# A change to a kernel

A Trainium2 kernel in raw Bass. Each change is traced through the code before it is run; then its result is given, and at the end why.

## The inputs

The reference program's inputs, by name, type and shape:

~~~text
L0_attn_x: float32 [32, 256, 128]
L0_attn_Wq: float32 [128, 128]
L0_attn_bq: float32 [128]
L0_attn_Wk: float32 [128, 128]
L0_attn_bk: float32 [128]
L0_attn_Wv: float32 [128, 128]
L0_attn_bv: float32 [128]
L0_attn_Wo: float32 [128, 128]
L0_attn_bo: float32 [128]
L0_attn_prior_lambda: float32 []
L0_ffn_gate_w: float32 [12, 128]
L0_ffn_expert_bias: float32 [12]
L0_ffn_w1: float32 [8, 256, 128]
L0_ffn_w2: float32 [8, 128, 256]
~~~

## The kernel

This version passes the check below. Parts that the changes do not touch are left out, as marked.

~~~python
from contextlib import ExitStack
import concourse.bass as bass
from concourse import mybir
F32 = mybir.dt.float32
F32R = mybir.dt.float32r
BF16 = mybir.dt.bfloat16
I32 = mybir.dt.int32
ALU = mybir.AluOpType
ACT = mybir.ActivationFunctionType
AX = mybir.AxisListType
P = 128
def wait(eng, sem, value):
# ... lines 13 to 21 left out
def build(nc, x, wq, bq, wk, bk, wv, bv, wo, bo, lam, gate, ebias, w1, w2, ident, tri, prior, out, reach):
    N, D = x.shape
    E = gate.shape[1]
    FE = w1.shape[1] // 256
    L = prior.shape[0]
# ... lines 27 to 34 left out
    SEG = ((4, 12), (0, 4), (16, 24), (40, 24), (0, 28), (28, 20), (48, 10), (58, 6))
    DENSE = (1, 7)
# ... lines 37 to 39 left out
    XB, YB = 16, 16
    TS = max(n for _, n in SEG)
    GS = 256
# ... lines 43 to 64 left out
    ROUTED = [q for q in range(NSEG) if q not in DENSE]
    NTH = {q: i for i, q in enumerate(ROUTED)}
    CAP = {q: groups[2] if q in (5, 6) else groups[q] for q in ROUTED}
    tiles = [n for _, n in SEG]
    chunks = [(n + 3) // 4 for n in tiles]
# ... lines 70 to 73 left out
    _, ZE = counted(ORDER, tiles)
    _, DE = counted(DENSE, [n // 2 for n in tiles])
    LB, _ = counted(DENSE, chunks)
    K0 = through(chunks)
    KB, KE = counted(ROUTED, chunks)
    H0 = through((n + 7) // 8 for n in tiles)
    OFF = [tiles[0] if q == 1 else 0 for q in range(NSEG)]
# ... lines 81 to 88 left out
    def added(b, step, q, t0, t1, each=1):
# ... lines 90 to 103 left out
    def plan(nxt):
# ... lines 105 to 113 left out
        if nxt in DENSE:
            at = {"stats": (0, 0), "moments": (0,), "rows": (3, 4), "turn": (5, 6), "gate": (6, 7), "low": (7, 8),
                  "first": (8,), "second": (9,), "weigh": (10,), "weights": (11,), "mix": (12,)}
        plans = {}
        for what, groups_at in at.items():
# ... lines 119 to 125 stand in the diff
    ROOM = {q: (CAP[q], NTH[q] % 2) for q in ROUTED}
    xg_all = {(n, i): nc.dram_tensor(f"xg{n}_{i}", (n * GS, 2 * D), BF16).ap() for n, i in sorted(set(ROOM.values()))}
    yg_all = {(n, i): nc.dram_tensor(f"yg{n}_{i}", (n * GS + 16, D), F32).ap() for n, i in sorted(set(ROOM.values()))}
    kq_kept = nc.dram_tensor("kq_kept", (P, 4, L), BF16).ap()
    PARTS = {room: {ROOM[3]: 2, ROOM[4]: 5}.get(room, 1) for room in ROOM.values()}
    xg = {q: xg_all[ROOM[q]] for q in ROUTED}
    yg = {q: yg_all[ROOM[q]] for q in ROUTED}
    with ExitStack() as ctx:
        def sb(name, shape, dt=F32):
            return ctx.enter_context(nc.sbuf_tensor(name, shape, dt))
        def sem(name):
            return ctx.enter_context(nc.semaphore(name))
# ... lines 138 to 148 left out
        tri_h = sb("tri_h", [P, P], BF16)
        ones_h = sb("ones_h", [P, P], BF16)
        zeros = sb("zeros", [P, 2 * D], BF16)
# ... lines 152 to 162 left out
        masked = sb("masked", [P, TS, E])
        eq = sb("eq", [P, TS, E])
        ranked = sb("ranked", [P, TS, E])
        first0 = sb("first0", [P, TS])
        first1 = sb("first1", [P, TS])
        top0 = sb("top0", [P, TS])
# ... lines 169 to 175 stand in the diff
        ND = max(tiles[q] for q in DENSE)
        mix = sb("mix", [P, ND, E])
        xd_hi = sb("xd_hi", [P, ND * P], BF16)
        xd_lo = sb("xd_lo", [P, ND * P], BF16)
        z0 = sb("z0", [P, TS])
        z1 = sb("z1", [P, TS])
# ... lines 182 to 185 left out
        n_shift = sb("n_shift", [P, FE])
# ... lines 187 to 192 left out
        slot_e = logits
# ... lines 194 to 228 left out
        k_op = sb("k_op", [P, 2, G, L], BF16)
# ... lines 230 to 240 left out
        banks = ctx.enter_context(nc.psum_tensor("banks", [P, 8, 512], F32))
# ... lines 242 to 244 left out
        zero_in = {k: sem(f"zero_in{k[0]}_{k[1]}") for k in xg_all}
        out_stored = sem("out_stored")
        pool_set, dve_set, pool_split, ffn_ready, tri_ready, attn_ready, attn_pool_ready = (
            sem("pool_set"), sem("dve_set"), sem("pool_split"), sem("ffn_ready"), sem("tri_ready"), sem("attn_ready"),
            sem("attn_pool_ready"))
        high_ready = sem("high_ready")
        zeros_ready = sem("zeros_ready")
        bias_ready = sem("bias_ready")
        waits_met = sem("waits_met")
        R = {n: sem(f"r_{n}") for n in (
            "stats_done aggr_done eps_added rstd_done xn_ready xn_turned xtf_ready gate_done hi_done split_done "
            "step gap_ready tanh_ready weights_ready chosen_ready ranked_done ranks_read "
            "owners_ready slots_ready zero_ready zero_added low_ready mix_ready").split()}
# ... lines 258 to 279 left out
        def _(sp):
            x_tiles = x.rearrange("(n p) d -> p n d", p=P)
            xv = x_all[:].rearrange("p (n d) -> p n d", d=D)
            def load_x(q):
# ... lines 284 to 295 stand in the diff
            sp.dma_start(gate_t[:], gate).then_inc(gate_in, 16)
# ... lines 297 to 302 stand in the diff
                sp.dma_start(wstage[:, n, :], w).then_inc(attn_in, 16)
            sp.dma_start(bias_rows[:, 0, :], bq.broadcast_to([P, D])).then_inc(attn_in, 16)
            sp.dma_start(bias_rows[:, 1, :], bk.broadcast_to([P, D])).then_inc(attn_in, 16)
            sp.dma_start(bv_b[:], bv.broadcast_to([P, D])).then_inc(attn_in, 16)
            sp.dma_start(bias_rows[:, 2, :], bo.broadcast_to([P, D])).then_inc(attn_in, 16)
            sp.dma_start(lam_b[:], lam.broadcast_to([P, 1])).then_inc(attn_in, 16)
# ... lines 309 to 317 stand in the diff
                both = min(2, groups[q] - g)
                if g == 0:
                    sp.wait_ge(scattered[NTH[q] % 2], landed(q))
                if pair >= RX // 2:
                    sp.wait_ge(C["up_done"], LAST[pair - RX // 2])
                sp.dma_start_transpose(x_cols[:, pair % (RX // 2), :, 0:both * GS],
                                       xg[q][g * GS:(g + both) * GS, :]).then_inc(cols_in[pair % (RX // 2)], 16)
            def store_y(q, g):
                m = EB[q] + g
                both = min(2, groups[q] - g)
                if g == 0:
                    used = [i for i in ROUTED if i < q and ROOM[i] == ROOM[q]]
                    wait(sp, combined, TE[used[-1]] if used else 0)
                wait(sp, C["y_ready"], GB[q] + g + both)
# ... lines 332 to 335 left out
            def store_out(q):
                t0, nt = SEG[q]
                if q in DENSE:
                    sp.wait_ge(dense_added, DE[q])
                else:
                    sp.wait_ge(combined, TE[q])
                sp.dma_start(out_tiles[:, t0:t0 + nt, :], xv[:, t0:t0 + nt, :]).then_inc(out_stored, 16)
# ... lines 343 to 356 left out
            def keep_rows(b):
                sp.wait_ge(A["kq_hi_ready"], b + 1)
                sp.wait_ge(A["kq_ready"], b + 1)
                wait(sp, kq_in[(b - 1) % 2], 96 * ((b - 1) // 2 + 1))
                for part, rows in enumerate((kq_hi, kq_lo)):
                    sp.dma_start(kq_kept[:, 2 * part:2 * part + 2, :], rows[:]).then_inc(kq_out, 16)
            def operand_row(b, i):
                if i == 0:
                    sp.wait_ge(kq_out, 32 * (b + 1))
                    wait(sp, A["shift_ready"], 2 * (b - 1))
                if i == 3:
                    wait(sp, A["st_done"], 16 * (b - 1))
                dst, which, part = ((q_in, 0, (0, 1, 0)), (k_op, 1, (0, 0, 1)))[i // 3]
                sp.dma_start(
                    dst[i % 3::4, b % 2, :, :],
                    kq_kept[:, 2 * part[i % 3] + which, :].rearrange("(g i) c -> i g c", g=G)).then_inc(kq_in[b % 2], 16)
# ... lines 373 to 397 left out
            store_out(6)
            sp.wait_ge(out_stored, 16 * (NSEG - HALF))
        U, Y, GR, GD, TF = (0, 1), (2, 3), 4, 5, 7
# ... lines 401 to 407 stand in the diff
                m = K0[q] + k
                wait(pe, R["xn_ready"], m + 1)
                wait(pe, R["xtf_ready"], m)
                t0, t1 = chunk(q, k)
                for t in range(t1 - t0):
                    mm = pe.transpose(banks[:, TF, bass.ts(t, P)], xn[:, (OFF[q] + t0 + t) % XB, :], ident_f[:])
                mm.then_inc(R["xn_turned"], 1)
            def gate_logits(q, k):
                m = K0[q] + k
                wait(pe, R["xtf_ready"], m + 1)
                if k == 0 and q not in DENSE:
                    wait(pe, R["ranks_read"], NTH[q])
                if q == 7:
                    pe.wait_ge(A["ot_ready"], NBATCH)
                t0, t1 = chunk(q, k)
                for t in range(t1 - t0):
                    mm = pe.matmul(banks[:, GD if q in DENSE else GR, bass.ts(t0 + t, E)], xt_f[:, m % 2, bass.ts(t, P)], gate_t[:],
                                   start=True, stop=True)
                mm.then_inc(R["gate_done"], 1)
            def count_ranks(q):
                nt = SEG[q][1]
# ... lines 429 to 440 stand in the diff
                    turn_tokens(q, k)
                    if k >= 1:
                        gate_logits(q, k - 1)
                if q == 0:
                    turn_tokens(1, 0)
                gate_logits(q, nk - 1)
# ... lines 447 to 465 left out
            def first_layer(n, hi, lo, e):
                for c in range(2):
# ... lines 468 to 472 left out
                    mm = pe.matmul(o, w_lo, hi, start=False, stop=True)
                mm.then_inc(C["up_done"], 1)
            def dense_up(q, g):
                n = GB[q] + g
                if g % (2 * FE) == 0:
                    pe.wait_ge(R["low_ready"], LB[q] + g // (2 * FE) + 1)
                wait(pe, C["h_ready"], n - 1)
                first_layer(n, xd_hi[:, bass.ts(g // FE, GS)], xd_lo[:, bass.ts(g // FE, GS)], g % FE * WE)
            def dense_down(q, g):
                down(q, g, g % FE * WE)
            def dense_experts(q, begun=0, nxt=None):
                for g in range(groups[q] + 2):
                    if begun <= g < groups[q]:
# ... lines 486 to 497 stand in the diff
                m = g + (EB[q] if q not in DENSE else EE[6] if q == 7 else 0)
                if g % 2 == 0:
                    wait(pe, C["y_ready"], n - 2 if g else n - 1)
                for c in range(2):
                    w = w_all[:, bass.ds(e + 512 + 2 * c * P, 2 * P)].bitcast(F32)
                    for j in range(2):
                        o = banks[:, Y[m // 2 % 2], bass.ts(2 * (m % 2) + j, P)]
                        mm = pe.matmul(o, h_f[:, n % 4, bass.ds(c * GS + j * P, P)], w, start=c == 0 and j == 0,
                                       stop=c == 1, skip_group_check=True)
                mm.then_inc(C["down_done"], 1)
# ... lines 508 to 510 left out
            def experts(q, nxt=None, b=None, held=None):
# ... lines 512 to 515 left out
                for g in range(ng + 2):
# ... lines 517 to 524 left out
                    for what, i in at.get(g, ()):
                        if what == "turn":
                            turn_tokens(nxt, i)
                        if what == "gate":
                            gate_logits(nxt, i)
                        if what == "ranks":
# ... lines 531 to 548 stand in the diff
                wait(pe, A["ot_ready"], b - 1)
                wait(pe, A["shift_ready"], 2 * b + 1 if b < NBATCH else 2 * b)
                wait(pe, A["x_added"], b - 1)
            def banks_back(q, nxt=None):
# ... lines 553 to 557 left out
            pe.wait_ge(zeros_ready, 1)
# ... lines 559 to 562 left out
            def turn_tokens_of(b):
# ... lines 564 to 566 left out
                for t in range(KT):
                    mm = pe.transpose(banks[:, MB(b), bass.ts(t, P)], a_xn[:, t, :], ident_f[:])
                mm.then_inc(A["xn_turned"], 1)
            def project(b):
                wait(pe, A["xt_ready"], b + 1)
                for which, w_hi, w_lo in ((0, wq_hi, wq_lo), (1, wk_hi, wk_lo)):
# ... lines 573 to 577 left out
                    mm = pe.matmul(o, w_lo[:], a_xt_hi[:], start=False, stop=True)
                mm.then_inc(A["kq_done"], 1)
            def values(b):
                wait(pe, A["xt_ready"], b + 1)
                wait(pe, A["shift_ready"], 2 * b - 1)
                for t in range(KT):
# ... lines 584 to 586 left out
                    mm = pe.matmul(o, a_xt_lo[:, bass.ts(t, P)], wv_hi[:], start=False, stop=True)
                mm.then_inc(A["v_done"], 1)
# ... lines 589 to 621 left out
            def prior_to_scores(b, u0):
                for u in (u0, u0 + 1):
                    for r in range(4):
                        mm = add_band(ST[u % 2], u % 8 // 4, r)
                    mm.then_inc(A["st_done"], 1)
            def prior_to_raws(rb, v0):
                for v in (v0, v0 + 1):
                    for r in range(4):
                        mm = add_band(MX[(16 * rb + v) % 3], raw_tile(v)[1], r)
                    mm.then_inc(A["raw_done"], 1)
            def weighted(b, par, w):
# ... lines 633 to 639 left out
                for j in range(J):
                    v = v_op[:, par, kt, J * k + j].rearrange("p s c -> p (s c)")[:, bass.ds(16 * gp, 32)]
                    mm = pe.matmul(banks[32 * j:32 * j + 32, PV, bass.ts(k, L)], v,
# ... lines 643 to 645 left out
            def turn_cols(b, par, gp):
                wait(pe, A["cols_ready"], 2 * b + gp + 1)
                o = banks[:, M[1], :].bitcast(BF16)
                for k in range(2):
                    for qt in range(KT):
                        mm = pe.transpose(o[:, bass.ts(2 * k + qt, P)],
                                          max_cols[:, gp, k, qt].rearrange("p j c -> p (j c)"), ident_h[:])
                mm.then_inc(A["cols_turned"], 1)
            def turn(b, par, ahead=True, main=True, behind=True, then=None, held=None):
                nxt = 1 - par
                for s in range(8):
# ... lines 657 to 686 left out
                    if s == 4:
                        if main:
                            weighted(b, par, 2)
                        if behind:
# ... lines 691 to 693 left out
                            for qt in range(KT):
                                for k in range(2):
                                    mm = pe.transpose(banks[:, M[1], bass.ts(2 * qt + k, P)],
                                                      ot_sb[:, k, bass.ts(qt, P)], ident_f[:])
                            mm.then_inc(A["ot_turned"], 1)
                    if s == 5:
                        if main:
                            weighted(b, par, 3)
                        if behind:
                            wait(pe, A["o_ready"], b)
                            for t in range(KT):
                                mm = pe.transpose(banks[:, M[1], bass.ts(t, P)], o_n[:, t, :], ident_f[:])
                            mm.then_inc(A["on_turned"], 1)
                    if s == 6:
                        if main:
                            weighted(b, par, 4)
                        if behind:
# ... lines 711 to 713 left out
                            for t in range(KT):
                                o = banks[:, M[0], bass.ts(t, P)]
                                pe.matmul(o, three_rows[:], bias_parts[:, 2, :], start=True, stop=False)
                                mm = pe.matmul(o, o_t[:, bass.ts(t, P)], wstage[:, 3, :], start=False, stop=True)
                            mm.then_inc(A["proj_done"], 1)
# ... lines 719 to 732 left out
            pe.wait_ge(attn_ready, 1)
# ... lines 734 to 749 left out
        def _(act):
            def token_cols(q, k):
                m = K0[q] + k
                wait(act, R["xn_turned"], m + 1)
                wait(act, R["gate_done"], m - 1)
                read = [d for d in DENSE if K0[d] <= m - 2 < K0[d + 1]]
                if read:
                    act.wait_ge(R["low_ready"], LB[read[0]] + m - 1 - K0[read[0]])
                t0, t1 = chunk(q, k)
                turned = banks[:, TF, 0:(t1 - t0) * P]
                if q not in DENSE:
                    act.activation(xt_f[:, m % 2, 0:(t1 - t0) * P], turned, ACT.Copy).then_inc(R["xtf_ready"], 1)
                    return
                if q == 7:
                    act.wait_ge(C["up_done"], GE[1])
                act.activation(xt_f[:, m % 2, 0:(t1 - t0) * P], turned, ACT.Copy)
                act.activation(xd_hi[:, t0 * P:t1 * P], turned, ACT.Copy).then_inc(R["xtf_ready"], 1)
# ... lines 767 to 792 left out
            def dense_experts(q, zero=(), nxt=None):
                for g in range(groups[q] + 2):
                    if g < groups[q]:
                        silu(q, g)
                    if g == 0 and q == 1:
                        weigh(1)
                    if g == 2 and q == 1:
                        for t in range(tiles[1]):
                            add_zero_expert(1, t)
# ... lines 802 to 809 stand in the diff
                if g % 2 == 0 and g + 1 < groups[q]:
                    return
                both = g % 2 + 1
# ... lines 813 to 815 left out
                act.activation(y_rows[:, first % RY:first % RY + both].rearrange("p a j d -> p (a j d)"),
                               banks[:, Y[m // 2 % 2], 0:both * GS], ACT.Copy).then_inc(C["y_ready"], both)
            def experts(q, nxt=None, zero=()):
                ng = groups[q]
                at = plan(nxt)
                for g in range(ng + 2):
# ... lines 822 to 828 left out
                    for what, i in at.get(g, ()):
                        if what == "turn":
                            token_cols(nxt, i)
                        if what == "weigh":
# ... lines 833 to 846 stand in the diff
                act.wait_ge(w1_in, 16)
                act.activation(wv4[:, :, 0:256], w1_f, ACT.Copy).then_inc(high_ready, 1)
            high_weights()
            route(0)
            def token_cols_of(b):
                wait(act, A["xn_turned"], b + 1)
                wait(act, A["v_done"], b)
                act.activation(a_xt_hi[:], banks[:, MB(b), 0:L], ACT.Copy).then_inc(A["xt_hi_ready"], 1)
# ... lines 855 to 859 left out
            def turn(b, par, ahead=True, main=True, behind=True, zero=None):
                for s in range(8):
                    if s == 2 and behind:
                        wait(act, A["pv_done"], 8 * b)
                        wait(act, A["ot_turned"], b - 1)
                        act.activation(ot_sb[:].rearrange("p k c -> p (k c)"),
                                       banks[:, PV, :], ACT.Copy).then_inc(A["ot_ready"], 1)
# ... lines 867 to 873 left out
                    if zero:
                        q, t0, t1 = zero
# ... lines 876 to 881 left out
                    if s == 5 and behind:
                        wait(act, A["on_turned"], b)
                        wait(act, A["proj_done"], b - 1)
                        act.activation(o_t[:], banks[:, M[1], 0:L], ACT.Copy).then_inc(A["o_ready2"], 1)
# ... lines 886 to 895 left out
            dense_experts(7)
        @block.gpsimd
        def _(pool):
            pool.memset(zeros[:], 0.0).then_inc(zeros_ready, 1)
            pool.memset(scan0[:], 0.0)
            pool.memset(scan1[:], 0.0)
# ... lines 902 to 912 stand in the diff
            pool.wait_ge(pool_set, 3)
            pool.memset(v_op[:, :, :, :, 0:3:2, HD:HD + 1], 1.0)
            def token_root(q, h):
                pool.wait_ge(R["aggr_done"], H0[q] + h + 1)
                half = slice(OFF[q] + 8 * h, OFF[q] + min(8 * h + 8, SEG[q][1]))
                pool.tensor_scalar(var_eps[:, half], meanvar[:, half, 1], EPS, 1.0, ALU.add,
                                   ALU.mult).then_inc(R["eps_added"], 1)
# ... lines 920 to 922 left out
            def token_root_all(q):
# ... lines 924 to 926 left out
                pool.tensor_scalar(var_eps[:, whole], meanvar[:, whole, 1], EPS, 1.0, ALU.add,
                                   ALU.mult).then_inc(R["eps_added"], nh)
# ... lines 929 to 933 left out
                    token_root(q, h)
            def pace(paced, c):
                if paced:
# ... lines 937 to 948 stand in the diff
                            xg[q], bass.IndirectOffsetOnAxis(slots[:, q % 4, c, t:t + 1], 0),
                            xs[:, NTH[q] % 2, t, :], None, bounds_check=CAP[q] * GS - 1,
                            oob_is_err=False).then_inc(scattered[NTH[q] % 2], 16)
            def gather_rows(q, t0, t1, paced=None):
# ... lines 953 to 955 left out
                wait(pool, combined, TB[q] + t1 - YB)
# ... lines 957 to 977 left out
            def root(S, b, n, ve, rs, mv):
                wait(pool, S["var_ready"], b + 1)
                alone(pool, waits_met)
                pool.tensor_scalar(ve[:], mv[:, :, 1], EPS, 1.0, ALU.add, ALU.mult).then_inc(S["rstd_step"], 1)
# ... lines 982 to 984 left out
            def norm_apply(S, b, tile0, n, mv, rs, dst):
# ... lines 986 to 991 left out
                pool.tensor_tensor(dst[:], dst[:], bc(rs[:], 2, D), ALU.mult).then_inc(S["xn_ready"], 1)
# ... lines 993 to 997 left out
            def spread(rows, q, t0, t1, b, steps, first=0):
                n = 2 * (t1 - t0)
                normed = b + (first > 5)
                for t in range(t0, t1):
                    at = [first + (2 * (t - t0) + c) * steps // n for c in range(2)]
                    if normed * 8 + 6 <= b * 8 + at[0] and normed + 3 < NBATCH:
                        batch_norm(normed + 3)
                        normed += 1
                    same = at[0] == at[1]
                    counts = [16 * b + 2 * at[0] + (1 if same else 2), 16 * b + 2 * at[1] + 2]
                    rows(q, t, t + 1, (A["st_done"], *counts))
                if normed * 8 + 6 <= b * 8 + first + steps and normed + 3 < NBATCH:
                    batch_norm(normed + 3)
# ... lines 1011 to 1019 left out
            def norm_turns(b0, b1):
                for b in range(b0, b1):
                    batch_norm(b + 3)
# ... lines 1023 to 1040 stand in the diff
            t0 = 0
            for b in range(4, 15):
                t1 = t0 + (3 if b in (6, 10) else 2)
                spread(gather_rows, 2, 2 * b - 8, 2 * b - 6, b, 4)
                spread(scatter_rows, 3, t0, t1, b, 4, 4)
                t0 = t1
# ... lines 1047 to 1050 left out
            for b in range(16, 24):
                t1 = t0 + 4 - b % 2
# ... lines 1053 to 1075 left out
        def _(dve):
# ... lines 1077 to 1094 left out
            def link(ins):
                steps[0] += 1
                ins.then_inc(R["step"], 1)
                dve.wait_ge(R["step"], steps[0])
            def token_stats(q, k):
                t0 = SEG[q][0]
                if k == 0 and q < HALF:
                    dve.wait_ge(x_in[q], 16)
                if k == 0 and q >= HALF:
                    dve.wait_ge(A["x_added"], (t0 + SEG[q][1]) // KT)
                for t in range(*chunk(q, k)):
                    i = dve.bn_stats(stats[:, OFF[q] + t, :], tile_cols(t0 + t))
                i.then_inc(R["stats_done"], 1)
            def token_moments(q, h):
                dve.wait_ge(R["stats_done"], min(K0[q] + 2 * h + 2, K0[q + 1]))
                wait(dve, R["xn_ready"], 0 if q == 1 else K0[q])
                for t in range(OFF[q] + 8 * h, OFF[q] + min(8 * h + 8, SEG[q][1])):
                    i = dve.bn_aggr(meanvar[:, t, :], stats[:, t, :])
                i.then_inc(R["aggr_done"], 1)
            def token_rows(q, k):
                dve.wait_ge(R["rstd_done"], H0[q] + k // 2 + 1)
                wait(dve, R["xn_turned"], 0 if q == 1 else K0[q] + max(0, k + 1 - XB // 4))
                for t in range(*chunk(q, k)):
                    o = OFF[q] + t
                    i = dve.tensor_scalar(xn[:, o % XB, :], tile_cols(SEG[q][0] + t), meanvar[:, o, 0:1],
                                          rstd[:, o:o + 1], ALU.subtract, ALU.mult)
                i.then_inc(R["xn_ready"], 1)
            def token_split(q, k):
                if NTH[q] >= 2:
                    dve.wait_ge(scattered[NTH[q] % 2], landed(ROUTED[NTH[q] - 2]))
                dve.wait_ge(R["xn_ready"], K0[q] + k + 1)
                t0, t1 = chunk(q, k)
                four, r0 = slice(t0, t1), (OFF[q] + t0) % XB
                dve.tensor_copy(xs[:, NTH[q] % 2, four, 0:D], xn[:, r0:r0 + t1 - t0, :]).then_inc(R["hi_done"], 1)
                dve.wait_ge(R["hi_done"], KB[q] + k + 1)
                dve.tensor_tensor(xs[:, NTH[q] % 2, four, D:2 * D], xn[:, r0:r0 + t1 - t0, :], xs[:, NTH[q] % 2, four, 0:D],
                                  ALU.subtract).then_inc(R["split_done"], 1)
# ... lines 1132 to 1146 left out
            def first_choice(q):
                best_expert(q)
                best_once(q)
# ... lines 1150 to 1155 left out
            def next_once(q):
                nt = SEG[q][1]
                link(dve.tensor_tensor(eq[:, 0:nt], masked[:, 0:nt], bc(top1[:, 0:nt], 2, E), ALU.is_equal))
                link(dve.tensor_tensor(ranked[:, 0:nt], eq[:, 0:nt], bc(rank[:], 1, nt), ALU.mult))
                link(dve.tensor_reduce(first1[:, 0:nt], ranked[:, 0:nt], AX.X, ALU.max))
                link(dve.tensor_tensor(hot1[:, 0:nt], bc(rank[:], 1, nt), bc(first1[:, 0:nt], 2, E), ALU.is_equal))
# ... lines 1162 to 1169 stand in the diff
            def weights(q):
                nt = SEG[q][1]
                dve.wait_ge(R["tanh_ready"], q + 1)
                dve.tensor_scalar(wts[:, q % 4, 0, 0:nt], tanh_gap[:, 0:nt], 0.25, 0.25, ALU.mult, ALU.add)
                dve.tensor_scalar(wts[:, q % 4, 1, 0:nt], tanh_gap[:, 0:nt], -0.25, 0.25, ALU.mult,
                                  ALU.add).then_inc(R["weights_ready"], 1)
# ... lines 1176 to 1179 left out
                link(dve.tensor_tensor(w_zero[:, 0:nt], z0[:, 0:nt], z1[:, 0:nt], ALU.add))
                wait(dve, R["zero_added"], ZE[q - 2] if q >= 2 else 0)
                link(dve.tensor_tensor(z_gain[:, 0:nt], w_zero[:, 0:nt], rstd[:, OFF[q]:OFF[q] + nt], ALU.mult))
                dve.tensor_scalar(z_scale[:, q % 2, 0:nt], z_gain[:, 0:nt], 1.0, None, ALU.add)
                dve.scalar_tensor_tensor(z_bias[:, q % 2, 0:nt], z_gain[:, 0:nt], -1.0, meanvar[:, OFF[q]:OFF[q] + nt, 0], ALU.mult,
                                         ALU.mult).then_inc(R["zero_ready"], 1)
# ... lines 1186 to 1193 stand in the diff
                link(dve.tensor_tensor(scan1[:, 4:], scan0[:, 4:], scan0[:, 3:3 + FE], ALU.add))
                link(dve.tensor_tensor(scan2[:, 4:], scan1[:, 4:], scan1[:, 2:2 + FE], ALU.add))
                link(dve.tensor_tensor(ends[:], scan2[:, 4:], scan2[:, 0:FE], ALU.add))
                dve.tensor_tensor(past[:], bc(first_slot[0:1, :], 2, FE), bc(ends[0:1, :], 1, NG), ALU.is_ge)
                link(dve.tensor_tensor(base[:, 0:FE], ends[:], scan0[:, 4:], ALU.subtract))
            def slot_owners(q):
                link(dve.tensor_reduce(owner_f[:], past[:], AX.X, ALU.add))
# ... lines 1201 to 1207 stand in the diff
                dve.wait_ge(R["ranks_read"], NTH[q] + 1)
                dve.tensor_tensor(pick0[:, 0:nt], slot_e[:, 0:nt], hot0[:, 0:nt], ALU.mult)
                link(dve.tensor_tensor(pick1[:, 0:nt], slot_e[:, 0:nt], hot1[:, 0:nt], ALU.mult))
                dve.tensor_reduce(slot0[:, 0:nt], pick0[:, 0:nt], AX.X, ALU.add)
                link(dve.tensor_reduce(slot1[:, 0:nt], pick1[:, 0:nt], AX.X, ALU.add))
                dve.tensor_scalar(slots[:, q % 4, 0, 0:nt], slot0[:, 0:nt], float(CAP[q] * GS), None, ALU.min)
# ... lines 1214 to 1217 left out
                slot_picks(q)
            def all_moments(q):
                for k in range(chunks[q]):
# ... lines 1221 to 1226 stand in the diff
            def low_weights():
                wv4 = w_all[:].rearrange("p (e c) -> p e c", c=WE)
                dve.wait_ge(high_ready, 1)
                dve.tensor_tensor(wv4[:, :, 256:512], w1_f, wv4[:, :, 0:256], ALU.subtract).then_inc(ffn_ready, 1)
            def all_splits(q):
                for k in range(chunks[q]):
# ... lines 1233 to 1238 left out
            def dense_low(q, k):
                t0, t1 = chunk(q, k)
# ... lines 1241 to 1244 left out
            def mixture(q):
# ... lines 1246 to 1248 left out
                dve.tensor_tensor(mix[:, 0:nt], pick0[:, 0:nt], pick1[:, 0:nt], ALU.add).then_inc(R["mix_ready"], 1)
                dve.wait_ge(R["mix_ready"], DENSE.index(q) + 1)
            def dense_sums(q, g):
                n = GB[q] + g
                dve.wait_ge(C["down_done"], n + 2)
                dve.wait_ge(R["zero_added"], ZE[q])
                wait(dve, C["y_ready"], n)
                m = g + (EE[6] if q == 7 else 0)
                for i in range(2):
                    for j in range(2):
                        t = g // FE * 2 + j
                        xt = tile_cols(SEG[q][0] + t)
                        y = dve.scalar_tensor_tensor(xt, banks[:, Y[m // 2 % 2], bass.ts(2 * i + j, P)],
                                                     mix[:, t, (g + i) % FE:(g + i) % FE + 1], xt, ALU.mult, ALU.add)
                        if i == 0 and j == 1:
                            link(y)
                y.then_inc(C["y_ready"], 2)
# ... lines 1266 to 1286 stand in the diff
            def combine(q, t):
                n = TB[q] + t
                dve.wait_ge(gathered[n % YB], 32 * (n // YB + 1))
# ... lines 1290 to 1293 left out
                dve.scalar_tensor_tensor(xt, y_back[:, n % YB, 1, :], wts[:, q % 4, 1, t:t + 1], xt,
                                         ALU.mult, ALU.add).then_inc(combined, 1)
# ... lines 1296 to 1362 left out
            def band_constants():
                done(dve.tensor_scalar(band[:], band[:], lam_b[0:96, 0:1], None, ALU.mult))
                done(dve.tensor_copy(band_parts[:], band[:]))
                done(dve.tensor_tensor(band[:], band[:], band_parts[:], ALU.subtract))
                dve.tensor_copy(band_parts[32:64, :], band[32:64, :])
                done(dve.tensor_copy(band_parts[64:96, :], band[64:96, :]))
                dve.tensor_tensor(band_parts[64:96, :], band[64:96, :], band_parts[64:96, :],
                                  ALU.subtract).then_inc(attn_ready, 1)
            def batch_stats(b):
                norm_stats(A, b, KT * b, KT, a_stats, a_meanvar)
            def batch_moments(b):
                norm_moments(A, b, KT, a_stats, a_meanvar)
# ... lines 1375 to 1390 left out
            def merge(b, par, gp):
# ... lines 1392 to 1395 left out
                dve.tensor_tensor(q_op[:, two, :].rearrange("p g c -> p (g c)"),
                                  banks[:, M[1], :].bitcast(BF16)[:, 0:2 * L],
                                  q_in[:, par, two, :].rearrange("p g c -> p (g c)"), ALU.add).then_inc(A["shift_ready"], 1)
            def take_values(b):
                wait(dve, A["v_done"], b + 1)
                dve.tensor_tensor(v_op[:, b % 2, :, :, 0:3:2, 0:HD],
                                  banks[:, M[1], 0:KT * D].rearrange("p (t h s d) -> p t h s d", t=KT, s=2, d=HD),
                                  bc(bv_b[:].rearrange("p (h s d) -> p h s d", s=2, d=HD), 1, KT),
                                  ALU.add).then_inc(A["v_ready"], 1)
            def token_low(b):
                wait(dve, A["xt_hi_ready"], b + 1)
                dve.tensor_tensor(a_xt_lo[:], banks[:, MB(b), 0:L], a_xt_hi[:], ALU.subtract).then_inc(A["xt_ready"], 1)
            def low_part_of(b):
                wait(dve, A["kq_hi_ready"], b + 1)
                dve.tensor_tensor(kq_lo[:].rearrange("p w c -> p (w c)"), banks[:, MB(b), :],
                                  kq_hi[:].rearrange("p w c -> p (w c)"), ALU.subtract).then_inc(A["kq_ready"], 1)
            def turn(b, par, ahead=True, main=True, behind=True):
                nxt = 1 - par
                for s in range(8):
# ... lines 1415 to 1434 left out
                    if s == 4 and behind:
# ... lines 1436 to 1440 left out
                        dve.tensor_tensor(o_n[:].rearrange("p q (h d) -> p q h d", d=HD), ov[:, :, :, 0:HD],
                                          bc(rden[:], 3, HD), ALU.mult).then_inc(A["o_ready"], 1)
# ... lines 1443 to 1451 left out
                    if s == 7 and behind:
# ... lines 1453 to 1455 left out
                        dve.tensor_tensor(xt, banks[:, M[0], 0:KT * D], xt,
                                          ALU.add).then_inc(A["x_added"], 1)
# ... lines 1458 to 1466 left out
            dve.wait_ge(pool_set, 2)
            dve.tensor_copy(ident_h[:], ident_f[:])
            dve.tensor_copy(tri_h[:], tri_f[:]).then_inc(tri_ready, 1)
            dense_low(1, 0)
            first_choice(0)
            second_choice(0)
            expert_bases(0)
            token_slots(0)
# ... lines 1475 to 1499 stand in the diff
            turn(0, 0, behind=False)
            for b in range(1, NBATCH):
                if b in PHASES:
# ... lines 1503 to 1509 left out
def kernel(**inputs):
# ... lines 1511 to 1516 left out
    B, L, D = x.shape
    w1, w2 = f32("L0_ffn_w1"), f32("L0_ffn_w2")
    FE, F, _ = w1.shape
# ... lines 1520 to 1525 left out
    prior = np.zeros_like(dist)
    for period, weight, sigma in ((1.0, 0.8, 0.5), (30.0, 0.4, 2.0)):
        prior = prior + np.float32(weight) * np.exp(-(dist - np.float32(period)) ** 2 / np.float32(2.0 * sigma ** 2))
# ... lines 1529 to 1552 left out
~~~

## The check

Each version is built for the chip and then run in the instruction-level simulator with its race detector on. The run must end, and the outputs must be finite and agree with the reference within bounds. A version can fail by a data race, a semaphore race, a deadlock, NaN or inf, wrong values, a read of memory that it has not written, or a refusal by the build. The simulator fills memory that was never written with NaN and refuses most reads of bytes that still belong to an earlier tile. The race detector takes semaphore waits and drains, with what follows from them, as order. Queue order serves between TensorE's matmuls and transposes, except in the row-tile case below; on another engine it does not order a compute instruction's write after an earlier compute instruction's read, whatever the distance. It also counts as data races, when nothing orders them, two engines on one PSUM bank and 32-partition quadrant, reads included; two matmuls from different row tiles of one tiling mode into one bank and quadrant; and two Pool instructions in which different Q7 cores both read or both write the same 16 partitions, the cores being counted from each operand's start partition. A wait on an engine's compute instruction covers its earlier compute instructions. Most reads of SBUF or PSUM bytes last written under another tensor's name are refused, padding included.

## Change 1, to the kernel above

~~~diff
--- before.py
+++ after.py
@@ -119,7 +119,8 @@
             for i, g in enumerate(groups_at):
                 plans.setdefault(g, []).append((what, i))
         return plans
-    BESIDE = 9
+    COLS = {9: (0, 1), 10: (2, 3), 12: (4, 5)}
+    GATES = {10: (0, 1), 11: (2, 3), 13: (4, 5)}
     def landed(q):
         return sum(32 * tiles[i] for i in ROUTED[NTH[q] % 2:NTH[q] + 1:2])
     assert D == P and FE * 256 == w1.shape[1] and KT == 2 and G * J == H and E == 12 and FE == 8
@@ -169,7 +170,9 @@
         top1 = sb("top1", [P, TS])
         hot0 = sb("hot0", [P, TS, E])
         hot1 = sb("hot1", [P, TS, E])
-        chosen = sb("chosen", [P, TS * E], BF16)
+        chosen = sb("chosen", [P, E, TS + 1], BF16)
+        earlier = sb("earlier", [P, E, TS + 1], BF16)
+        go_on = sb("go_on", [P, E, TS + 1], BF16)
         gap = sb("gap", [P, TS])
         tanh_gap = sb("tanh_gap", [P, TS])
         wts = sb("wts", [P, 4, 2, TS])
@@ -284,12 +287,12 @@
                 t0, nt = SEG[q]
                 sp.dma_start(xv[:, t0:t0 + nt, :], x_tiles[:, t0:t0 + nt, :]).then_inc(x_in[q], 16)
             def clear(n, i, part=0):
+                if part == 0:
+                    sp.dma_start(yg_all[n, i][n * GS:n * GS + 16, :],
+                                 zeros[0:16, :].bitcast(F32)).then_inc(zero_in[n, i], 16)
                 rows = xg_all[n, i].rearrange("(n p) c -> p n c", p=P)
                 k = 2 * n // PARTS[n, i]
                 sp.dma_start(rows[:, part * k:part * k + k, :], bc(zeros[:], 1, k)).then_inc(zero_in[n, i], 16)
-                if part:
-                    return
-                sp.dma_start(yg_all[n, i][n * GS:n * GS + 16, :], zeros[0:16, :].bitcast(F32)).then_inc(zero_in[n, i], 16)
             load_x(0)
             sp.dma_start(ident_f[:], ident).then_inc(consts_in, 16)
             sp.dma_start(tri_f[:], tri).then_inc(consts_in, 16)
@@ -297,6 +300,9 @@
             sp.dma_start(ebias_b[:], ebias.broadcast_to([P, E])).then_inc(gate_in, 16)
             load_x(1)
             sp.dma_start(big[:, 0:FE * 256], w1).then_inc(w1_in, 16)
+            load_x(2)
+            sp.wait_ge(zeros_ready, 1)
+            clear(*ROOM[0])
             sp.dma_start(w_all[:].bitcast(F32).rearrange("p (e f) -> p e f", e=FE)[:, :, 256:512],
                          w2.rearrange("p (e f) -> p e f", e=FE)).then_inc(w2_in, 16)
             for n, w in enumerate((wq, wk, wv, wo)):
@@ -309,9 +315,6 @@
             for r in range(3):
                 sp.dma_start(band[32 * r:32 * r + 32, :],
                              prior[L // 2 - 32:L // 2, L // 2 - 32 - reach:L // 2 + reach]).then_inc(attn_in, 16)
-            load_x(2)
-            sp.wait_ge(pool_set, 1)
-            clear(*ROOM[0])
             clear(*ROOM[2])
             def load_cols(q, g):
                 pair = (EB[q] + g) // 2
@@ -401,7 +404,9 @@
         ST, MX, PV, M = (0, 1), (2, 3, 4), 5, (6, 7)
         def MB(b):
             return PV if b < 2 else M[0]
-        RB, RK = 6, 0
+        RB = 6
+        def ranks_of():
+            return banks[:, RB, 0:E * (TS + 1)].rearrange("p (e t) -> p e t", e=E)
         @block.tensor
         def _(pe):
             def turn_tokens(q, k):
@@ -429,12 +434,10 @@
                 wait(pe, R["chosen_ready"], NTH[q] + 1)
                 if q == 0:
                     pe.wait_ge(tri_ready, 1)
-                pe.matmul(banks[:, RB, RK:RK + nt * E], tri_h[:], chosen[:, 0:nt * E], start=True, stop=False,
-                          skip_group_check=True)
-                for k in range(1, nt + 1):
-                    mm = pe.matmul(banks[:, RB, RK + k * E:RK + (nt + 1) * E], ones_h[:],
-                                   chosen[:, 0:(nt + 1 - k) * E], start=False, stop=k == nt, skip_group_check=True)
-                mm.then_inc(R["ranked_done"], 1)
+                pe.matmul(banks[:, RB, 0:E * (TS + 1)], ones_h[:], earlier[:].rearrange("p e t -> p (e t)"),
+                          start=True, stop=False, skip_group_check=True)
+                pe.matmul(ranks_of()[:, :, 0:nt], tri_h[:], chosen[:, :, 1:nt + 1],
+                          start=False, stop=True, skip_group_check=True).then_inc(R["ranked_done"], 1)
             def route(q):
                 nk = chunks[q]
                 for k in range(nk):
@@ -486,12 +489,13 @@
                         dense_up(q, g)
                     if q == 1 and g == 2:
                         pe.wait_ge(w2_in, 16)
-                    if g >= 2:
-                        dense_down(q, g - 2)
-                    if nxt and BESIDE <= g < BESIDE + chunks[nxt]:
-                        turn_tokens(nxt, g - BESIDE)
-                    if nxt and BESIDE < g <= BESIDE + chunks[nxt]:
-                        gate_logits(nxt, g - BESIDE - 1)
+                    for half in range(2):
+                        if nxt and g in GATES:
+                            gate_logits(nxt, GATES[g][half])
+                        if nxt and g in COLS:
+                            turn_tokens(nxt, COLS[g][half])
+                        if g >= 2 and half == 0:
+                            dense_down(q, g - 2)
             def down(q, g, e):
                 n = GB[q] + g
                 wait(pe, C["h_ready"], n + 1)
@@ -531,18 +535,18 @@
                             count_ranks(nxt)
                     if q == 0 and g == 1:
                         turn_tokens_of(0)
-                    if q == 0 and g == 6:
+                    if q == 0 and g == 3:
                         count_ranks(2)
-                    if q == 0 and g == 11:
+                    if q == 0 and g == 10:
                         pe.wait_ge(attn_pool_ready, 1)
                         pe.wait_ge(bias_ready, 1)
                         project(0)
-                    if q == 0 and g == 12:
+                    if q == 0 and g == 11:
                         pe.wait_ge(R["xtf_ready"], K0[3])
                         values(0)
-                    if q == 0 and g == 14:
+                    if q == 0 and g == 13:
                         turn_tokens_of(1)
-                    if q == 0 and g == 16:
+                    if q == 0 and g == 15:
                         project(1)
             def banks_left(b):
                 pe.wait_ge(A["max_done"], 16 * b + 10 if b < NBATCH else 16 * b)
@@ -802,8 +806,9 @@
                     if g >= 3:
                         for i in zero[2 * g - 6:2 * g - 4]:
                             add_zero_expert(*i)
-                    if nxt and BESIDE <= g < BESIDE + chunks[nxt]:
-                        token_cols(nxt, g - BESIDE)
+                    if nxt:
+                        for k in COLS.get(g, ()):
+                            token_cols(nxt, k)
             def take_y(q, g):
                 n = GB[q] + g
                 m = EB[q] + g
@@ -833,14 +838,13 @@
                             weigh(nxt)
                     if q == 0 and g == 1:
                         token_cols_of(0)
-                    if q == 0 and g == 5:
+                    if q == 0 and g == 2:
                         weigh(2)
-                    if q == 0 and g == 11:
-                        act.wait_ge(attn_ready, 1)
+                    if q == 0 and g == 10:
                         high_part(0)
-                    if q == 0 and g == 14:
+                    if q == 0 and g == 13:
                         token_cols_of(1)
-                    if q == 0 and g == 16:
+                    if q == 0 and g == 15:
                         high_part(1)
             wv4 = w_all[:].rearrange("p (e c) -> p e c", c=WE)
             def high_weights():
@@ -902,11 +906,15 @@
             pool.memset(scan2[:], 0.0)
             pool.memset(base[:], FAR)
             pool.memset(ones_h[:], 1.0)
+            pool.memset(chosen[:], 0.0)
+            pool.memset(go_on[:], 1.0)
             pool.iota(first_slot[:], pattern=[[GS, NG]], base=0, channel_multiplier=0,
                       allow_small_or_imprecise_dtypes=True)
             pool.iota(rank[:], pattern=[[-1, E]], base=E, channel_multiplier=0,
                       allow_small_or_imprecise_dtypes=True).then_inc(pool_set, 1)
             pool.memset(neg_half[:], -0.5)
+            pool.wait_ge(pool_set, 1)
+            pool.memset(go_on[:, :, 0:1], 0.0)
             pool.memset(q_in[:], 0.0).then_inc(pool_set, 1)
             pool.memset(max_cols[:], 0.0)
             pool.memset(v_op[:], 0.0).then_inc(pool_set, 1)
@@ -937,12 +945,15 @@
                     pool.wait_ge(paced[0], paced[1 + c])
             def scatter_rows(q, t0, t1, paced=None):
                 if t0 == 0:
-                    pool.wait_ge(R["split_done"], KE[q])
+                    if q != 2:
+                        pool.wait_ge(R["split_done"], KE[q])
                     pool.wait_ge(R["slots_ready"], NTH[q] + 1)
                     pool.wait_ge(zero_in[ROOM[q]], 16 * PARTS[ROOM[q]] + 16)
                     used = [i for i in ROUTED if i < q and ROOM[i] == ROOM[q]]
                     wait(pool, C["up_done"], GE[used[-1]] if used else 0)
                 for t in range(t0, t1):
+                    if q == 2 and t % 4 == 0:
+                        pool.wait_ge(R["split_done"], KB[q] + t // 4 + 1)
                     for c in range(2):
                         pace(paced, c)
                         pool.indirect_dma_start(
@@ -1023,18 +1034,18 @@
             token_roots(0)
             token_roots(1)
             attention_constants()
-            scatter_rows(0, 0, 6)
+            scatter_rows(0, 0, 7)
             token_root_all(2)
-            scatter_rows(0, 6, 12)
+            scatter_rows(0, 7, 12)
             batch_norm(0)
             batch_norm(1)
-            scatter_rows(2, 0, 9)
+            scatter_rows(2, 0, 10)
             gather_rows(0, 0, 4)
             batch_norm(2)
-            for b, t0, t1 in ((0, 9, 12), (1, 12, 16), (2, 16, 20)):
+            for b, t0, t1 in ((0, 10, 13), (1, 13, 17), (2, 17, 21)):
                 spread(gather_rows, 0, 4 + 2 * b, 6 + 2 * b, b, 4)
                 spread(scatter_rows, 2, t0, t1, b, 4, 4)
-            spread(scatter_rows, 2, 20, 24, 3, 4)
+            spread(scatter_rows, 2, 21, 24, 3, 4)
             norm_turns(3, 4)
             gather_rows(0, 10, 12)
             token_roots(3)
@@ -1162,8 +1173,11 @@
                 if q in DENSE:
                     return
                 wait(dve, R["ranked_done"], NTH[q])
-                dve.tensor_tensor(chosen[:, 0:nt * E].rearrange("p (t e) -> p t e", e=E), hot0[:, 0:nt], hot1[:, 0:nt],
-                                  ALU.add).then_inc(R["chosen_ready"], 1)
+                link(dve.tensor_tensor(chosen[:, :, 1:nt + 1].rearrange("p e t -> p t e"), hot0[:, 0:nt], hot1[:, 0:nt],
+                                       ALU.add))
+                dve.tensor_tensor_scan(earlier[:].rearrange("p e t -> p (e t)"), go_on[:].rearrange("p e t -> p (e t)"),
+                                       chosen[:].rearrange("p e t -> p (e t)"), 0.0, ALU.mult,
+                                       ALU.add).then_inc(R["chosen_ready"], 1)
             def second_choice(q):
                 next_expert(q)
                 next_once(q)
@@ -1186,8 +1200,8 @@
             def expert_bases(q):
                 nt = SEG[q][1]
                 dve.wait_ge(R["ranked_done"], NTH[q] + 1)
-                counts = banks[:, RB, RK + nt * E:RK + nt * E + FE]
-                link(dve.tensor_scalar(n_shift[:], counts, 1.0 / GS, (GS - 1.0) / GS - 0.5 + 0.5 / GS,
+                counts = ranks_of()[:, 0:FE, nt:nt + 1]
+                link(dve.tensor_scalar(n_shift[:].unsqueeze(2), counts, 1.0 / GS, (GS - 1.0) / GS - 0.5 + 0.5 / GS,
                                        ALU.mult, ALU.add))
                 link(dve.tensor_scalar(n_round[:], n_shift[:], MAGIC, None, ALU.add))
                 link(dve.tensor_scalar(scan0[:, 4:], n_round[:], -MAGIC, float(GS), ALU.add, ALU.mult))
@@ -1201,7 +1215,7 @@
                 dve.tensor_scalar(owner[:, q % 4, 0:NG], owner_f[:], FE - 1.0, float(WE), ALU.min,
                                   ALU.mult).then_inc(R["owners_ready"], 1)
                 nt = SEG[q][1]
-                dve.tensor_tensor(slot_e[:, 0:nt], banks[:, RB, RK:RK + nt * E].rearrange("p (t e) -> p t e", e=E),
+                dve.tensor_tensor(slot_e[:, 0:nt], ranks_of()[:, :, 0:nt].rearrange("p e t -> p t e"),
                                   bc(base[:], 1, nt), ALU.add).then_inc(R["ranks_read"], 1)
             def slot_picks(q):
                 nt = SEG[q][1]
@@ -1221,6 +1235,10 @@
                     token_stats(q, k)
                     if k % 2 == 1 or k == chunks[q] - 1:
                         token_moments(q, k // 2)
+            def halves_of(q, h):
+                for k in range(2 * h, min(2 * h + 2, chunks[q])):
+                    token_stats(q, k)
+                token_moments(q, h)
             def all_rows(q):
                 for k in range(chunks[q]):
                     token_rows(q, k)
@@ -1266,21 +1284,12 @@
                 if g % FE == FE - 2:
                     dve.wait_ge(C["y_ready"], n + 2)
                     alone(dve, dense_added)
-            def dense_experts(q, nxt=None):
+            def dense_experts(q):
                 after = {p: ((5, 12 + p),) for p in range(8)}
                 after.update((p, ((6, p - 8),)) for p in range(8, 12))
                 for g in range(groups[q] + 3):
-                    if nxt and BESIDE - 1 <= g < BESIDE + chunks[nxt] - 1:
-                        k = g - BESIDE + 1
-                        if k >= 4:
-                            token_split(nxt, k - 4)
-                            dve.wait_ge(R["split_done"], KB[nxt] + k - 3)
-                        token_rows(nxt, k)
                     if g >= 3 and g % 2 == 1:
                         dense_sums(q, g - 3)
-                        if nxt and g == 9:
-                            batch_stats(0)
-                            batch_moments(0)
                         if q == 7:
                             for late, t in after.get((g - 3) // 2, ()):
                                 combine(late, t)
@@ -1475,25 +1484,45 @@
             weights(0)
             low_weights()
             choices(1)
-            all_moments(2)
-            dense_experts(1, 2)
+            dense_sums(1, 0)
+            halves_of(2, 0)
+            dense_sums(1, 2)
+            halves_of(2, 1)
+            halves_of(2, 2)
+            dense_sums(1, 4)
+            token_rows(2, 0)
+            token_rows(2, 1)
+            dense_sums(1, 6)
+            batch_stats(0)
+            batch_moments(0)
+            token_rows(2, 2)
+            token_rows(2, 3)
+            dense_sums(1, 8)
+            token_split(2, 0)
+            token_split(2, 1)
+            dve.wait_ge(R["split_done"], KB[2] + 2)
+            token_rows(2, 4)
+            token_rows(2, 5)
+            dense_sums(1, 10)
+            token_split(2, 2)
+            token_split(2, 3)
+            first_choice(2)
+            dense_sums(1, 12)
+            second_choice(2)
+            dense_sums(1, 14)
             batch_stats(1)
             batch_moments(1)
-            for k in range(2, 4):
-                token_split(2, k)
-            first_choice(2)
-            second_choice(2)
-            token_split(2, 4)
-            token_split(2, 5)
             expert_bases(2)
             token_slots(2)
             weights(2)
+            token_split(2, 4)
+            token_split(2, 5)
             token_low(0)
             bias_constants()
             key_constants()
-            band_constants()
             low_part_of(0)
             take_values(0)
+            band_constants()
             token_low(1)
             low_part_of(1)
             turn(-1, 1, main=False, behind=False)
~~~

### Trace

1. Hunks in order.
   - `BESIDE` becomes `COLS`/`GATES`.
   - `chosen` becomes [P, E, TS+1]; new SBUF `earlier` and `go_on`, bf16.
   - SP: `clear` stores the yg tail first; `load_x(2)` and `clear(*ROOM[0])` move up, and the guard is `zeros_ready` instead of `pool_set`.
   - PE: bank 6 is viewed as (e t), and the ranks take two matmuls; dense beside-work is paired; hooks in `experts(0)` move earlier.
   - ACT: the same schedule; its `attn_ready` wait goes.
   - Pool: three memsets and a wait; `scatter_rows` waits `split_done` per four tiles for q=2; the splits are 7/5 and 10,13,17,21,24.
   - DVE: a scan after `chosen`; counts and slots are read in the new layout; the q=2 work is written out between `dense_sums(1, ·)`; `band_constants` moves later.

2. Space. Each buffer is 12·29·2 = 696 B, where the old `chosen` was 672 B. Growth is about 1.4 KB per partition; no total can be formed from the printed lines. Bank 6 takes 348·4 = 1392 B, under 2048.

3. Are the ranks the same numbers? `chosen[:, :, 1:nt+1]` holds tile t at column t+1, and column 0 is zero from the memset and never written after. The scan computes state·go_on + chosen. With `go_on[:, :, 0:1]` at 0 it restarts per expert, so `earlier[e,t]` is the sum over tiles 0..t-1. The ones matmul gives position t all partitions' earlier tiles; tri then adds tile t. Position nt gets the total, untouched by tri, whose columns are 0:nt. The old loop gave exactly these. For q=5 (nt=20) after q=4 (nt=28), columns 21..28 of `chosen` are stale, but they feed only positions above 20, which nobody reads. Sums are at most 28, exact in bf16.

4. Accumulation bits: the first matmul has start=True over all 348 columns, setting their bits; the second, start=False, adds on its strided columns. This matches the Trainium skill's PSUM page on `first_mm` and later matmuls. The output [12 by 29, nt] and the moving operand have matching shapes.

5. Who writes the scan inputs first? Pool memsets `chosen` and `go_on`, then `pool.wait_ge(pool_set, 1)`, then column 0 of `go_on`, then `q_in` with `pool_set` 2. DVE has `dve.wait_ge(pool_set, 2)` before `second_choice(0)`, covering all three. PE reads `ones_h` behind `tri_ready`, itself behind that wait.

6. Scan hazards: the write of `chosen` is under `link`, so the scan sees it. Rewriting for the next q waits `ranked_done` NTH[q], which ends PE's read of both buffers. Bank 6 rewritten by `count_ranks(2)` waits `chosen_ready` 2, issued after `slot_picks(0)` waited `ranks_read` 1. The operands are SBUF tensors starting at partition 0, so no quadrant question. Whether the builder objects to a bf16 scan output, the Trainium skill does not say; values are exact and nothing printed refuses it.

7. SP: does `clear(*ROOM[0])` read `zeros` too early? `pool.memset(zeros[:], 0.0).then_inc(zeros_ready, 1)` against `sp.wait_ge(zeros_ready, 1)` closes it. The zero_in total is still 16·PARTS+16. Reordering within `clear` changes no count.

8. PE/ACT beside the dense group. Chunks are 3,1,6, so K0[2]=4. At g=9, turns 0 and 1; ACT copies 0 and 1 (the second wants `gate_done` 4, already met by q=0 and q=1). At g=10, gate 0 (`xtf_ready` 5), turn 2 (6), down 8; then gate 1 (6), turn 3 (7). ACT copy 2 wants `gate_done` 5, copy 3 wants 6; both gates precede the turn concerned. At g=11, gates 2, 3. At g=12, turns 4, 5: copies want `gate_done` 7 and 8, met. At g=13, gates 4, 5. No cycle.

9. DVE against PE. `token_rows(2, 0)` and 1 stand after sums 4, which need downs 0..5, done by g=7; PE needs the rows at g=9. Rows 2, 3 follow sums 6 (down 7, g=9, placed after turn 0 only) and are needed at g=10. Rows 4, 5 follow sums 8 (down 9, g=11) and are needed at g=12. Down 8 wants `y_ready` 6, given by sums 4; down 12 wants 10, given by sums 8. `first_choice(2)` follows sums 10 and needs gate 5 at g=13; PE's later downs 14, 15 need 12, already given. Sums 0..14 are all present, eight calls as in the removed loop.

10. Could rows 4, 5 overwrite `xn` still being read? Slots 0..7 are read by splits 0, 1; `dve.wait_ge(R["split_done"], KB[2] + 2)` stands between. PE's reads are covered by `xn_turned` K0[2]+1 and +2. Rows 3 reuse q=1's slots 12..15, covered by `xn_turned` 4.

11. `halves_of`: moments h wait `stats_done`, which also covers earlier DVE reads of `meanvar`. `token_root_all(2)` is after `scatter_rows(0, 0, 7)`, which needs only q=0 results and the clear, so `rstd_done` arrives before sums 6 is wanted. `batch_stats(0)` follows sums 6, completing tiles 0, 1; `batch_stats(1)` follows sums 14, completing tiles 2, 3.

12. Scatter q=2, KB=3: t=0 waits 4, t=4 waits 5, t=8 waits 6; t=12 waits 7, t=16 waits 8, t=20 waits 9. `spread` calls each tile singly, so every multiple of four is met. Tiles 10, 11 lie under the wait of t=8. Splits 4, 5 come after `weights(2)`, and the first call stops at tile 9, so Pool does not block on them.

13. Does dropping ACT's `attn_ready` lose an order? Keeping it would have hung, since `band_constants` now follows `take_values(0)`. `high_part(0)` reads what `project(0)` wrote; PE waited `attn_pool_ready` and `bias_ready`. `band_parts` is for PE's bands, behind `pe.wait_ge(attn_ready, 1)`. The body of `high_part` is left out. The chain token_low(0), project at g=10, high_part, low_part_of, values at g=11, take_values, turn_tokens_of(1) at g=13 goes forward only.

14. `count_ranks(2)` at g=3 needs `second_choice(2)`, before sums 12. `weigh(2)` on ACT at g=2 needs its gap, also then. `down(0,0)` wants the last dense sums, before `expert_bases(2)`. No loop.

15. Forecast: no fault found. The riskiest access is DVE's scan over `chosen`/`go_on`, closed by `dve.wait_ge(pool_set, 2)` and the `link`. What remains open is a builder check on the bf16 scan and ACT's removed wait.

Verdict before the run: it passes the check (chance of passing: 77 in 100).

### Result

The version passed the check.

## Why change 1 passed

A near version failed with a data race:

~~~text
RaceCondition: Single-core race (core 0)
WRITE(k_op) without proper synchronization with prior op WRITE(k_op) which is DVE instruction #303, but this WRITE is only synchronized with DVE instructions through #300. The current op is SDMA packets on HWDGE queue of SP (qSPDynamicHW) engines 0,1,2,3,4,5,6,7,8,9,10,11,12,13,14,15 (#45 on engine 0).
Prior Instruction I-27245 : DVE TensorCopy wait:S[dve_set]>=6 out=[dt.bfloat16@k_op_set:[[2048, 128], [1, 2048]]] in=[dt.float32@k_rows_set:[[2, 128], [0, 2048]]] 
[cut]
~~~

From that version to this one:

~~~diff
--- before.py
+++ after.py
@@ -1520,7 +1520,7 @@
             token_low(0)
             bias_constants()
+            key_constants()
             low_part_of(0)
             take_values(0)
-            key_constants()
             band_constants()
             token_low(1)
~~~

The place most easily broken is the order of the DVE constants around `low_part_of(0)`. SP writes rows of `k_op` in `operand_row`. Its path back to DVE runs through `sp.wait_ge(A["kq_ready"], b + 1)` in `keep_rows`, then `kq_out`, awaited at `i == 0`. `kq_ready` is raised by `low_part_of(b)`.

The check's rule, stated with the check, is that a wait on an engine's compute instruction covers its earlier compute instructions; it covers no later ones. Here `key_constants()` stands before `low_part_of(0)`, so `kq_ready` 1 also covers its fill of `k_op`. The order before the change, `key_constants()`, `band_constants()`, `low_part_of(0)`, gave the same protection. Only `band_constants()` may move after `take_values(0)`: PE takes it through `pe.wait_ge(attn_ready, 1)`.

The near version put `key_constants()` after `take_values(0)`. The message names both writes: a DVE TensorCopy (#303) into `k_op_set`, all 128 partitions by 2048 elements, and a DMA on SP's queue into `k_op` ordered only through DVE #300. That #300 is `low_part_of(0)` is likely; the body of `key_constants` is left out. Nothing made SP wait for the fill, which could land over freshly loaded rows.

On a chip. No chip run of this version is shown, and a pass in the simulator leaves that open.

The trace in hindsight. The forecast was right. Steps 3, 8, 9 and 12 carry most of it, and their counts hold on recount. The trace never tested the order that the near version breaks: step 13 follows `low_part_of(0)` and `take_values(0)` but omits `key_constants()` and `k_op`, and step 15 names the scan as the riskiest access.

Step 14 is false: "needs `second_choice(2)`, before sums 12". The code has `dense_sums(1, 12)`, then `second_choice(2)`, then `dense_sums(1, 14)`; no cycle follows from that.

The pass settles, for build and simulator, step 6's doubt on the bf16 scan output and step 13's on ACT's removed `attn_ready` wait. Step 13 rested on the left-out body of `high_part`.

To carry over. When constant set-up on one engine is moved past an instruction whose semaphore another queue awaits, check every buffer that set-up fills: the wait covers only what was issued before the awaited instruction.
